# A change to a kernel

A Trainium2 kernel in Tile for eight cores. Each change is traced through the code before it is run; then its result is given, and at the end why.

## The inputs

From the reference program:

~~~python
kernel_name = 'mk_sandwich_d1_jaxref_r8_f4ca7e'
~~~

The reference program's inputs, by name, type and shape, before any split over the cores:

~~~text
L0_attn_x: bfloat16 [8, 512, 128]
L0_attn_w_q: bfloat16 [16, 64, 128]
L0_attn_w_k: bfloat16 [16, 64, 128]
L0_attn_w_v: bfloat16 [16, 64, 128]
L0_attn_w_o: bfloat16 [1024, 128]
L0_ffn_wqkv: bfloat16 [2, 128, 1536]
L0_ffn_q_scale: bfloat16 [2, 64]
L0_ffn_k_scale: bfloat16 [2, 64]
L0_ffn_wo: bfloat16 [2, 512, 128]
L0_ffn_ln_g: bfloat16 [2, 128]
L0_ffn_ln_b: bfloat16 [2, 128]
L0_ffn_w1: bfloat16 [2, 128, 682]
L0_ffn_b1: bfloat16 [2, 682]
L0_ffn_w2: bfloat16 [2, 341, 128]
L0_ffn_b2: bfloat16 [2, 128]
~~~

## The kernel

This version passes the check below. Lines that stand in the diff are not repeated here, as marked.

~~~python
import math
import numpy as np
import ml_dtypes
import concourse.bass as bass
from concourse import mybir
BF = mybir.dt.bfloat16
F32 = mybir.dt.float32
AF = mybir.ActivationFunctionType
OP = mybir.AluOpType
AX = mybir.AxisListType
T = 512
HID = 341
SET_E = "natural_log_exp_and_others"
SET_G = "gelu_and_others"
def input_shard_spec():
    return {"L0_attn_x": (("core_a", "core_b", "hbm"), None, None)}
def _const_mats():
    eye = np.eye(128, dtype=np.float64)
    cen = eye - 1.0 / 128
    cl = cen.copy()
    cl[64:] = 0
    cu = cen.copy()
    cu[:64] = 0
    ones = np.full((128, 128), 1.0 / 128)
    brow = np.zeros((128, 128))
    brow[0] = 1
    brow[32] = 1
    blk = np.zeros((128, 2))
    blk[:64, 0] = 1
    blk[64:, 1] = 1
    key = np.arange(128)[:, None]
    q = np.arange(64)[None, :]
# ... lines 33 to 42 stand in the diff
    half = np.arange(0, dh, 2, dtype=np.float32)
    inv = (1.0 / 10000.0 ** (half / dh)).astype(np.float32)
    t = np.arange(T, dtype=np.float32)
    fr = t[:, None] * inv[None, :]
    fr = np.concatenate([fr, fr], axis=-1).astype(np.float64)
    base = ((half + 0.4 * dh) / (1.4 * dh)).astype(np.float64)
    power = (t.astype(np.float64) - T // 2) / 32.0
    sc = base[None, :] ** power[:, None]
    sc = np.concatenate([sc, sc], axis=-1)
    sgn = np.where(np.arange(dh) < 32, -1.0, 1.0)
    a = np.stack([np.cos(fr) * sc, np.cos(fr) / sc], axis=1)
    b = np.stack([np.sin(fr) * sc * sgn, np.sin(fr) / sc * sgn], axis=1)
    a = a.reshape(4, 128, 2, 64).transpose(1, 0, 2, 3).reshape(128, 512)
    b = b.reshape(4, 128, 2, 64).transpose(1, 0, 2, 3).reshape(128, 512)
    return np.concatenate([a, b], axis=1).astype(np.float32)
def kernel(tc, ins, outs):
    nc = tc.nc
    PS = bass.MemoryType.PSUM
    x = ins["L0_attn_x"]
    out = outs[0]
    ca, cb = _const_mats()
    ca_d = nc.inline_tensor(ca, name="const_a")
    cb_d = nc.inline_tensor(cb, name="const_b")
    rope_d = nc.inline_tensor(_rope_tables(), name="const_rope")
# ... lines 67 to 77 stand in the diff
            ld = nc.scalar.preload_act_table_set(table)
            for i in phase["insts"]:
                tc.add_manual_dep(ld.ins, i.ins.name, nosync, reason="table order")
            phase["load"], phase["insts"] = ld, []
        def act(o, i, f, **kw):
            r = nc.scalar.activation(o, i, f, **kw)
            if phase["load"] is not None:
                tc.add_manual_dep(r.ins, phase["load"].ins.name, nosync, reason="table order")
            phase["insts"].append(r)
            return r
        def M(name="psm"):
            return psM.tile([128, 512], F32, name=name, tag="M")
        xT = cst.tile([128, T], BF, name="xT")
        wT = [cst.tile([128, 1024], BF, name=f"w{i}T") for i in range(3)]
        cat = cst.tile([128, ca_d.shape[1]], BF, name="cat")
        cbt = cst.tile([128, cb_d.shape[1]], BF, name="cbt")
        rope = cst.tile([128, 2, 4, 2, 64], F32, name="rope")
        nc.scalar.dma_start(out=cat[:], in_=ca_d[:, :])
        nc.sync.dma_start_transpose(out=xT[:].unsqueeze(1), in_=x[0])
        for wt, nm in zip(wT, ("L0_attn_w_q", "L0_attn_w_k", "L0_attn_w_v")):
            nc.sync.dma_start_transpose(out=wt[:].unsqueeze(1), in_=ins[nm][:, :, :].flatten_outer_dims())
        new_phase(SET_E)
        eye = cat[:, 0:128]
        cen = cat[:, 128:256]
        ones = cat[:, 256:384]
        blk = cat[:, 384:386]
# ... lines 104 to 118 stand in the diff
        b1z = cst.tile([128, 2, 6, 128], BF, name="b1z")
        V1 = cst.tile([128, 4, 16, 65], BF, name="V1")
# ... lines 121 to 173 stand in the diff
        xn = cst.tile([128, T], BF, name="xn")
        QT = cst.tile([128, 8, T], BF, name="QT")
        KT = cst.tile([128, 8, T], BF, name="KT")
        OT = cst.tile([128, 8, T], BF, name="OT")
# ... lines 178 to 183 stand in the diff
            dps = M("xps")
# ... lines 185 to 257 stand in the diff
                    for j in range(2):
                        for par in range(2):
                            hl = 2 * j + par
                            nc.tensor.matmul(
                                O[:, hl * 65:hl * 65 + 65],
                                lhsT=P[:, par, bi, j, :],
                                rhs=V1[:, kb, 4 * qd + hl, :],
# ... lines 265 to 293 stand in the diff
                o = 32 * hf
                s2 = qk_s[:, l, :, 32 - o:64 - o].unsqueeze(1).to_broadcast([128, 4, 2, 32])
                nc.gpsimd.tensor_tensor(tabB[:, l, :, :, o:o + 32], rope[:, 1, :, :, o:o + 32], s2, OP.mult)
        def prep_ffn(l):
            if l == 0:
                nc.vector.tensor_copy(vecf[:], vecs[:])
            for ag in range(2):
                dst = w1g[:, l, 3 * ag:3 * ag + 3].rearrange("p a b -> p (a b)")[:, 0:HID]
                nc.gpsimd.tensor_scalar(dst, w1[:, l, ag * HID:(ag + 1) * HID], vecf[:, 0, l:l + 1], None, OP.mult)
                bps = M("b1ps")
                nc.tensor.matmul(bps[0:1, 0:HID], lhsT=vecs[:, 1, l:l + 1], rhs=w1[:, l, ag * HID:(ag + 1) * HID], start=True, stop=True)
                full = wk.tile([1, HID], F32, name="b1full")
                nc.vector.tensor_tensor(full[:], bps[0:1, 0:HID], b1r[:, l, ag * HID:(ag + 1) * HID], OP.add)
# ... lines 307 to 320 stand in the diff
            ap = M("aps")
            for p in range(8):
                nc.tensor.matmul(ap[:, :n], lhsT=wo1c[:, p, :], rhs=OT[:, p, cs], start=(p == 0), stop=(p == 7))
            rs = ln_rs(ap[:, :n], n)
# ... lines 325 to 421 stand in the diff
                p = M("gp")
                for ci in range(3):
                    s = slice(ci * 128, (ci + 1) * 128)
                    nc.tensor.matmul(p[:, s], lhsT=b1z[:, l, 3 * ag + ci], rhs=brow, start=True, stop=False)
                    nc.tensor.matmul(p[:, s], lhsT=w1g[:, l, 3 * ag + ci], rhs=hn[:], start=False, stop=True)
# ... lines 427 to 494 stand in the diff
~~~

## The check

Each version is built for the chip and then run in the instruction-level simulator with its race detector on. The run must end, and the outputs must be finite and agree with the reference within bounds. A version can fail by a data race, a semaphore race, a deadlock, NaN or inf, wrong values, a read of memory that it has not written, or a refusal by the build. The simulator fills memory that was never written with NaN and refuses most reads of bytes that still belong to an earlier tile. Tile gives a tile its slot at its first write; tiles of one tag take their slots in the order in which the code first writes them, while other ready work may be reordered; a deadlock over slots is found when the kernel is built. The race detector takes semaphore waits and drains, with what follows from them, as order. Queue order serves between TensorE's matmuls and transposes, except in the row-tile case below; on another engine it does not order a compute instruction's write after an earlier compute instruction's read, whatever the distance. It also counts as data races, when nothing orders them, two engines on one PSUM bank and 32-partition quadrant, reads included; two matmuls from different row tiles of one tiling mode into one bank and quadrant; and two Pool instructions in which different Q7 cores both read or both write the same 16 partitions, the cores being counted from each operand's start partition. A wait on an engine's compute instruction covers its earlier compute instructions. Most reads of SBUF or PSUM bytes last written under another tensor's name are refused, padding included.

## Change 1, to the kernel above

~~~diff
--- before.py
+++ after.py
@@ -33,10 +33,14 @@
     ok = (key - q >= 0) & (key - q <= 64)
     m = np.where(ok, 0.0, -1e30)
     m_first = np.where(ok & (key >= 64), 0.0, -1e30)
-    std = np.concatenate([m, m] * 2, axis=1)
-    first = np.concatenate([m_first, m] * 2, axis=1)
+    std = np.concatenate([m, m] * 4, axis=1)
+    first = np.concatenate([m_first, m] * 4, axis=1)
+    el = eye.copy()
+    el[64:] = 0
+    eu = eye.copy()
+    eu[:64] = 0
     a = np.concatenate([eye, cen, ones, blk], axis=1)
-    b = np.concatenate([cl, cu, brow, std, first], axis=1)
+    b = np.concatenate([cl, cu, brow, std, first, el, eu], axis=1)
     return a.astype(ml_dtypes.bfloat16), b.astype(ml_dtypes.bfloat16)
 def _rope_tables():
     dh = 64
@@ -67,11 +71,9 @@
     nosync = mybir.DependencyInfo(mybir.DependencyClass.NoSync, mybir.DependencyReason.DATA)
     with (
         tc.tile_pool(name="cst", bufs=1) as cst,
-        tc.tile_pool(name="wk", bufs=3) as wk,
+        tc.tile_pool(name="wk", bufs=4) as wk,
         tc.tile_pool(name="pp", bufs=6) as pp,
-        tc.tile_pool(name="psS", bufs=2, space=PS) as psS,
-        tc.tile_pool(name="psO", bufs=1, space=PS) as psO,
-        tc.tile_pool(name="psM", bufs=3, space=PS) as psM,
+        tc.tile_pool(name="psM", bufs=8, space=PS) as psM,
     ):
         phase = {"load": None, "insts": []}
         def new_phase(table):
@@ -104,15 +106,16 @@
         cen_l = cbt[:, 0:128]
         cen_u = cbt[:, 128:256]
         brow = cbt[:, 256:384]
-        m_std = cbt[:, 384:640]
-        m_first = cbt[:, 640:896]
+        m_std = cbt[:, 384:896]
+        m_first = cbt[:, 896:1408]
+        eye_l = cbt[:, 1408:1536]
+        eye_u = cbt[:, 1536:1664]
         wqkv = cst.tile([128, 2, 1536], BF, name="wqkv")
         qk_s = cst.tile([128, 2, 2, 64], BF, name="qk_s")
         wo1 = cst.tile([128, 8, 128], BF, name="wo1")
-        woz = cst.tile([128, 2, 2, 4, 128], BF, name="woz")
+        wo = cst.tile([128, 2, 4, 128], BF, name="wo")
         w1 = cst.tile([128, 2, 2 * HID], BF, name="w1")
-        w2z = cst.tile([128, 2, 2, 3, 128], BF, name="w2z")
-        w2f = cst.tile([128, 3, 128], BF, name="w2f")
+        w2 = cst.tile([128, 2, 3, 128], BF, name="w2")
         b1r = cst.tile([1, 2, 2 * HID], BF, name="b1r")
         vecs = cst.tile([128, 3, 2], BF, name="vecs")
         w1g = cst.tile([128, 2, 6, 128], BF, name="w1g")
@@ -121,53 +124,44 @@
         VO = cst.tile([128, 2, 4, 8, 65], BF, name="VO")
         VE = cst.tile([128, 2, 4, 8, 65], BF, name="VE")
         QK = cst.tile([128, 2, 8, 64 + T], BF, name="QK")
-        OTL = cst.tile([128, 2, 4, T + 2], BF, name="OTL")
-        UT = cst.tile([128, 2, 3, T + 2], BF, name="UT")
-        XS0 = cst.tile([128, T + 1], BF, name="XS0")
+        OTL = cst.tile([128, 2, 4, T], BF, name="OTL")
+        UT = cst.tile([128, 2, 3, T], BF, name="UT")
+        XS = [cst.tile([128, T + 1], BF, name=f"XS{i}") for i in range(4)]
         eps = cst.tile([128, 1], F32, name="eps")
         lnb = cst.tile([128, 1], F32, name="lnb")
         nc.vector.memset(eps[:], 1e-5)
+        mhalf = cst.tile([128, 2], F32, name="mhalf")
+        nc.vector.memset(mhalf[:], -0.5)
         nc.vector.memset(lnb[:], 0.5 * 17 * math.log(2.0))
         nc.gpsimd.memset(V1[:, :, :, 64:65], 1.0)
-        nc.gpsimd.memset(woz[:, :, 0, :, 64:128], 0.0)
-        nc.gpsimd.memset(woz[:, :, 1, :, 0:64], 0.0)
-        nc.gpsimd.memset(w2z[:], 0.0)
-        nc.gpsimd.memset(w2f[:, 2], 0.0)
-        nc.vector.memset(XS0[:], 0.0)
+        nc.gpsimd.memset(w2[64:128, :, 2], 0.0)
+        for t_ in XS:
+            nc.gpsimd.memset(t_[:], 0.0)
         nc.vector.memset(b1z[:], 0.0)
-        nc.vector.memset(w1g[:], 0.0)
+        nc.vector.memset(w1g[:, :, 2:6:3, 85:128], 0.0)
         sp = nc.sync.dma_start
+        sp(out=wo1[:], in_=ins["L0_attn_w_o"][:, :].rearrange("(k p) d -> p k d", p=128))
         sp(out=wqkv[:, 0], in_=ins["L0_ffn_wqkv"][0])
-        sp(out=wo1[:], in_=ins["L0_attn_w_o"][:, :].rearrange("(k p) d -> p k d", p=128))
         sp(out=cbt[:], in_=cb_d[:, :])
         sp(out=rope[:].rearrange("p a b c d -> p (a b c d)"), in_=rope_d[:, :])
         for i, nm in enumerate(("L0_ffn_q_scale", "L0_ffn_k_scale")):
             sp(out=qk_s[:, :, i, :], in_=ins[nm][:, :].partition_broadcast(128))
-        with nc.allow_non_contiguous_dma(reason="small vectors and half rows"):
+        with nc.allow_non_contiguous_dma(reason="small vectors"):
+            sp(out=wo[:], in_=ins["L0_ffn_wo"][:, :, :].rearrange("l (k p) d -> p l k d", p=128))
+            for i, nm in enumerate(("L0_ffn_ln_g", "L0_ffn_ln_b", "L0_ffn_b2")):
+                sp(out=vecs[:, i, :], in_=ins[nm][:, :].rearrange("l p -> p l"), allow_slow_non_contiguous=True)
+            sp(out=w1[:], in_=ins["L0_ffn_w1"][:, :, :].rearrange("l c n -> c l n"))
+            sp(out=b1r[:], in_=ins["L0_ffn_b1"][:, :].unsqueeze(0))
             for l in range(2):
-                if l == 1:
-                    sp(out=wqkv[:, 1], in_=ins["L0_ffn_wqkv"][1])
-                for h in range(2):
-                    c = slice(64 * h, 64 * h + 64)
-                    sp(out=woz[:, l, h, :, c], in_=ins["L0_ffn_wo"][l].rearrange("(k p) d -> p k d", p=128)[:, :, c])
-                if l == 0:
-                    for i, nm in enumerate(("L0_ffn_ln_g", "L0_ffn_ln_b", "L0_ffn_b2")):
-                        sp(out=vecs[:, i, :], in_=ins[nm][:, :].rearrange("l p -> p l"), allow_slow_non_contiguous=True)
-                    sp(out=w1[:], in_=ins["L0_ffn_w1"][:, :, :].rearrange("l c n -> c l n"))
-                    sp(out=b1r[:], in_=ins["L0_ffn_b1"][:, :].unsqueeze(0))
-                    for h in range(2):
-                        c = slice(64 * h, 64 * h + 64)
-                        sp(out=w2z[:, l, h, 0:2, c], in_=ins["L0_ffn_w2"][l][0:256].rearrange("(k p) d -> p k d", p=128)[:, :, c])
-                        sp(out=w2z[:85, l, h, 2, c], in_=ins["L0_ffn_w2"][l][256:341][:, c])
-                else:
-                    sp(out=w2f[:, 0:2], in_=ins["L0_ffn_w2"][l][0:256].rearrange("(k p) d -> p k d", p=128))
-                    sp(out=w2f[:85, 2], in_=ins["L0_ffn_w2"][l][256:341])
+                sp(out=w2[:, l, 0:2], in_=ins["L0_ffn_w2"][l][0:256].rearrange("(k p) d -> p k d", p=128))
+            sp(out=w2[:85, :, 2], in_=ins["L0_ffn_w2"][:, 256:341].rearrange("l p d -> p l d"))
+            sp(out=wqkv[:, 1], in_=ins["L0_ffn_wqkv"][1])
         def ln_rs(dps, n):
             sq = wk.tile([128, 256], BF, name="lnsq")
             nc.scalar.activation(sq[:, :n], dps, AF.Square)
             vps = M("varps")
             nc.tensor.matmul(vps[:, :n], lhsT=ones, rhs=sq[:, :n], start=True, stop=True)
-            rs = wk.tile([128, 256], F32, name="lnrs", bufs=4)
+            rs = wk.tile([128, 256], F32, name="lnrs")
             act(rs[:, :n], vps[:, :n], AF.Ln, bias=eps[:])
             act(rs[:, :n], rs[:, :n], AF.Exp, scale=-0.5)
             return rs
@@ -178,6 +172,16 @@
         RL = cst.tile([128, 16 + 16, 4], F32, name="RL")
         x1 = cst.tile([128, T], BF, name="x1")
         x1n = cst.tile([128, 4, 128], BF, name="x1n")
+        vecf = cst.tile([128, 3, 2], F32, name="vecf")
+        wo1c = cst.tile([128, 8, 128], BF, name="wo1c")
+        wsum = cst.tile([128, 8], F32, name="wsum")
+        tabA = cst.tile([128, 2, 4, 2, 64], BF, name="tabA")
+        tabB = cst.tile([128, 2, 4, 2, 64], BF, name="tabB")
+        w2c = cst.tile([128, 3, 128], BF, name="w2c")
+        w2s = cst.tile([128, 3], F32, name="w2s")
+        mine = cst.tile([128, 4, 128], BF, name="mine")
+        every = [cst.tile([128, 8, 256], BF, name=f"every{h}") for h in range(2)]
+        st = {"proj": [0, 0], "att": [0] * 4, "step": [0] * 4, "prep": 0}
         def project(h):
             c0 = 256 * h
             cs = slice(c0, c0 + 256)
@@ -185,73 +189,77 @@
             nc.tensor.matmul(dps[:, :256], lhsT=cen, rhs=xT[:, cs], start=True, stop=True)
             rs = ln_rs(dps[:, :256], 256)
             nc.vector.tensor_tensor(xn[:, cs], dps[:, :256], rs[:, :256], OP.mult)
-            k = 0
-            def qk(qd):
-                nonlocal k
+            yield
+            k = h
+            for qd in range(4):
                 for dst, w in ((QT, wT[0]), (KT, wT[1])):
                     ps = M("qkps")
                     p3 = ps[:].rearrange("p (a t) -> p a t", a=2)
                     for i in range(2):
                         p = 2 * qd + i
                         nc.tensor.matmul(p3[:, i, :], lhsT=w[:, p * 128:(p + 1) * 128], rhs=xn[:, cs], start=True, stop=True)
+                    k += 1
                     if k % 2 == 0 and h == 0:
                         nc.scalar.activation(dst[:, 2 * qd:2 * qd + 2, cs], p3, AF.Copy)
                     else:
                         nc.vector.tensor_copy(dst[:, 2 * qd:2 * qd + 2, cs], p3)
-                    k += 1
-            def v(c, i):
-                nonlocal k
-                ps = M("vps")
-                nc.tensor.matmul(ps[:], lhsT=xn[:, c * 128:(c + 1) * 128], rhs=wT[2][:, i * 512:(i + 1) * 512], start=True, stop=True)
-                src = ps[:].rearrange("p (b d) -> p b d", d=64)
-                if k % 2 == 0 and h == 0:
-                    nc.scalar.activation(V1[:, c, 8 * i:8 * i + 8, 0:64], src, AF.Copy)
-                else:
-                    nc.vector.tensor_copy(V1[:, c, 8 * i:8 * i + 8, 0:64], src)
-                k += 1
-            for qd in range(4):
-                qk(qd)
-                v(2 * h + qd % 2, qd // 2)
-        def norm_O(O, idx):
+                if qd % 2 == 0:
+                    i = qd // 2
+                    for c in (2 * h, 2 * h + 1):
+                        ps = M("vps")
+                        nc.tensor.matmul(ps[:], lhsT=xn[:, c * 128:(c + 1) * 128], rhs=wT[2][:, i * 512:(i + 1) * 512], start=True, stop=True)
+                        src = ps[:].rearrange("p (b d) -> p b d", d=64)
+                        if c == 0:
+                            nc.scalar.activation(V1[:, c, 8 * i:8 * i + 8, 0:64], src, AF.Copy)
+                        else:
+                            nc.vector.tensor_copy(V1[:, c, 8 * i:8 * i + 8, 0:64], src)
+                st["proj"][h] = qd + 1
+                yield
+        def norm_O(O, idx, on):
             o3 = O[:, 0:260].rearrange("p (b d) -> p b d", d=65)
             rl = RL[:, idx, :]
             nc.vector.reciprocal(rl.unsqueeze(2), o3[:, :, 64:65])
-            on = wk.tile([128, 256], BF, name="on", bufs=4)
             nc.vector.tensor_tensor(
-                on[:].rearrange("p (b d) -> p b d", d=64), o3[:, :, 0:64],
+                on.rearrange("p (b d) -> p b d", d=64), o3[:, :, 0:64],
                 rl.unsqueeze(2).to_broadcast([128, 4, 64]), OP.mult,
             )
-            tp = psM.tile([128, 2, 128], BF, name="otps", tag="M")
-            for i in range(2):
+        def transposed(on, n):
+            tp = psM.tile([128, n, 128], BF, name="otps", tag="M")
+            for i in range(n):
                 nc.tensor.transpose(tp[:, i, :], on[:, i * 128:(i + 1) * 128], eye)
             return tp
-        def attn1(c):
-            cs = slice(c * 128, (c + 1) * 128)
-            for qd in range(4):
+        quads = [(c, qd) for c in range(4) for qd in range(4)]
+        def attn_lane():
+            while quads:
+                c, qd = quads.pop(0)
+                while st["proj"][0] <= qd or (c >= 2 and st["proj"][1] <= qd):
+                    yield
+                cs = slice(c * 128, (c + 1) * 128)
                 blocks = list(range(c, -1, -1))
                 groups = [blocks[i:i + 2] for i in range(0, len(blocks), 2)]
                 Ps = []
                 for g in groups:
-                    S = psS.tile([128, 2, 512], F32, name="S", tag="S")
+                    S = [M("Se"), M("So")]
                     n = len(g)
                     for bi, kb in enumerate(g):
                         for j in range(2):
                             for par in range(2):
                                 r0 = par * 64
                                 nc.tensor.matmul(
-                                    S[:, par, (bi * 2 + j) * 128:(bi * 2 + j + 1) * 128],
+                                    S[par][:, (bi * 2 + j) * 128:(bi * 2 + j + 1) * 128],
                                     lhsT=KT[r0:r0 + 64, 2 * qd + j, kb * 128:(kb + 1) * 128],
                                     rhs=QT[r0:r0 + 64, 2 * qd + j, cs],
                                     start=True, stop=True,
                                 )
                     P = pp.tile([128, 2, 2, 2, 128], BF, name="P")
-                    act(P[:, :, 0:n].rearrange("p a b j q -> p a (b j q)"), S[:, :, 0:n * 256], AF.Exp, scale=0.125)
-                    if g[0] == c:
-                        for par in range(2):
+                    for par in range(2):
+                        act(P[:, par, 0:n].rearrange("p b j q -> p (b j q)"), S[par][:, 0:n * 256], AF.Exp, scale=0.125)
+                        if g[0] == c:
                             pv = P[:, par, 0]
                             nc.gpsimd.affine_select(pv, pv, pattern=[[0, 2], [1, 128]], compare_op=OP.is_ge, fill=0.0, base=0, channel_multiplier=-1)
                     Ps.append((g, P))
-                O = psO.tile([128, 512], F32, name="O", tag="O")
+                    yield
+                O = M("O")
                 order = [(kb, bi, P) for g, P in Ps for bi, kb in enumerate(g)]
                 order = order[1:] + order[:1]
                 for ki, (kb, bi, P) in enumerate(order):
@@ -265,29 +273,13 @@
                                 start=(ki == 0 and hl == 0), stop=(ki == len(order) - 1),
                                 skip_group_check=True,
                             )
-                tp = norm_O(O, 4 * c + qd)
+                on = wk.tile([128, 256], BF, name="on")
+                norm_O(O, 4 * c + qd, on[:])
+                yield
+                tp = transposed(on, 2)
                 nc.vector.tensor_copy(OT[:, 2 * qd:2 * qd + 2, cs], tp[:])
-        project(0)
-        attn1(0)
-        attn1(1)
-        project(1)
-        vecf = cst.tile([128, 3, 2], F32, name="vecf")
-        wo1c = cst.tile([128, 8, 128], BF, name="wo1c")
-        wsum = cst.tile([128, 8], F32, name="wsum")
-        tabA = cst.tile([128, 2, 4, 2, 64], BF, name="tabA")
-        tabB = cst.tile([128, 2, 4, 2, 64], BF, name="tabB")
-        w2c = cst.tile([128, 3, 128], BF, name="w2c")
-        w2s = cst.tile([128, 3], F32, name="w2s")
-        def prep0():
-            nc.vector.tensor_reduce(wsum[:], wo1[:], AX.X, OP.add)
-            nc.vector.tensor_scalar(wsum[:], wsum[:], 1.0 / 128, None, OP.mult)
-            nc.vector.tensor_tensor(wo1c[:], wo1[:], wsum[:].unsqueeze(2).to_broadcast([128, 8, 128]), OP.subtract)
-            nc.gpsimd.memset(VO[:, :, :, :, 64:65], 1.0)
-            nc.gpsimd.memset(VE[0:64, :, 0], 0.0)
-            nc.gpsimd.memset(QK[:, :, :, 0:64], 0.0)
-            for t_ in (OTL, UT):
-                nc.gpsimd.memset(t_[:, :, :, 0:1], 0.0)
-                nc.gpsimd.memset(t_[:, :, :, T + 1:T + 2], 0.0)
+                st["att"][c] += 1
+                yield
         def prep_tab(l):
             nc.gpsimd.tensor_tensor(tabA[:, l], rope[:, 0], qk_s[:, l].unsqueeze(1).to_broadcast([128, 4, 2, 64]), OP.mult)
             for hf in range(2):
@@ -307,14 +299,44 @@
                 bz = b1z[:, l, 3 * ag:3 * ag + 3].rearrange("p a b -> p (a b)")
                 nc.vector.tensor_copy(bz[0:1, 0:HID], full[:])
                 nc.vector.tensor_tensor(bz[32:33, 0:HID], full[:], bz[0:1, 0:HID], OP.subtract)
-        def prep_w2c():
-            nc.vector.tensor_reduce(w2s[:], w2f[:], AX.X, OP.add)
+                yield
+        def prep():
+            while st["proj"][1] < 1:
+                yield
+            nc.gpsimd.memset(VO[:, :, :, :, 64:65], 1.0)
+            nc.gpsimd.memset(VE[0:64, :, 0], 0.0)
+            nc.gpsimd.memset(QK[:, :, :, 0:64], 0.0)
+            nc.vector.tensor_reduce(wsum[:], wo1[:], AX.X, OP.add)
+            nc.vector.tensor_scalar(wsum[:], wsum[:], 1.0 / 128, None, OP.mult)
+            yield
+            nc.gpsimd.tensor_tensor(wo1c[:], wo1[:], wsum[:].unsqueeze(2).to_broadcast([128, 8, 128]), OP.subtract)
+            prep_tab(0)
+            while st["att"][2] < 2:
+                yield
+            yield from prep_ffn(0)
+            st["prep"] = 1
+            yield from prep_ffn(1)
+            prep_tab(1)
+            st["prep"] = 2
+            nc.vector.tensor_reduce(w2s[:], w2[:, 1], AX.X, OP.add)
             nc.vector.tensor_scalar(w2s[:], w2s[:], 1.0 / 128, None, OP.mult)
-            nc.vector.tensor_tensor(w2c[:], w2f[:], w2s[:].unsqueeze(2).to_broadcast([128, 3, 128]), OP.subtract)
-        prep0()
-        prep_tab(0)
-        attn1(2)
-        attn1(3)
+            yield
+            nc.gpsimd.tensor_tensor(w2c[:], w2[:, 1], w2s[:].unsqueeze(2).to_broadcast([128, 3, 128]), OP.subtract)
+            yield
+            for u in range(4):
+                while st["step"][u] < 4:
+                    yield
+                x1p = psM.tile([128, 128], BF, name="x1p", tag="M")
+                h, j = divmod(u, 2)
+                while st["step"][2 * h + 1] < 4:
+                    yield
+                nc.tensor.transpose(x1p[:], x1[:, 256 * h + j:256 * h + 256:2], eye)
+                nc.vector.tensor_copy(x1n[:, u], x1p[:])
+                yield
+        def skew(dst, u, f):
+            for hp in range(2):
+                r = slice(64 * hp, 64 * hp + 64)
+                f(dst[r, u * 128 + hp:u * 128 + hp + 128], r)
         def resid1(u):
             cs = slice(u * 128, (u + 1) * 128)
             n = 128
@@ -325,97 +347,113 @@
             t1 = wk.tile([128, 128], BF, name="t1")
             nc.vector.tensor_tensor(t1[:], ap[:, :n], rs[:, :n], OP.mult)
             nc.vector.tensor_tensor(x1[:, cs], t1[:], xT[:, cs], OP.add)
+            yield
             dps = M("dps")
             nc.tensor.matmul(dps[:, :n], lhsT=cen, rhs=x1[:, cs], start=True, stop=True)
             rs = ln_rs(dps[:, :n], n)
-            for hp in range(2):
-                r = slice(64 * hp, 64 * hp + 64)
-                nc.vector.tensor_tensor(XS0[r, u * 128 + hp:u * 128 + hp + n], dps[r, :n], rs[r, :n], OP.mult)
-        def local_attn(l, u, XS, XA):
-            cs = slice(u * 128, (u + 1) * 128)
+            skew(XS[0], u, lambda o, r: nc.vector.tensor_tensor(o, dps[r, :n], rs[r, :n], OP.mult))
+            yield
+        def local_attn(l, u, X, XA):
+            c0 = u * 128
+            cs = slice(c0, c0 + 128)
+            SQ = wk.tile([128, 8, 128], BF, name="SQ")
+            for i in range(2):
+                sqp = M("sqp")
+                for b in range(4):
+                    col = i * 512 + b * 128
+                    nc.tensor.matmul(sqp[:, b * 128:(b + 1) * 128], lhsT=wqkv[:, l, col:col + 128], rhs=X[:, cs], start=True, stop=True)
+                nc.scalar.activation(SQ[:, 4 * i:4 * i + 4].rearrange("p a t -> p (a t)"), sqp[:], AF.Square)
+            yield
             vp = M("vp")
-            nc.tensor.matmul(vp[:], lhsT=XS[:, cs], rhs=wqkv[:, l, 1024:1536], start=True, stop=True)
+            nc.tensor.matmul(vp[:], lhsT=X[:, cs], rhs=wqkv[:, l, 1024:1536], start=True, stop=True)
+            ssp = M("ssp")
+            for b in range(8):
+                nc.tensor.matmul(ssp[:, 2 * b:2 * b + 2], lhsT=SQ[:, b, :], rhs=blk, start=True, stop=True)
+            rn = wk.tile([128, 16], F32, name="rn")
+            nc.vector.tensor_scalar(rn[:], ssp[:, 0:16], 1e-24, None, OP.max)
+            act(rn[:], rn[:], AF.Ln, scale=float(2 ** 17))
+            act(rn[:], rn[:], AF.Exp, scale=-0.5, bias=lnb[:])
             nc.scalar.activation(VO[:, l, u, :, 0:64], vp[:].rearrange("p (h d) -> p h d", d=64), AF.Copy)
             nc.sync.dma_start(out=VE[64:128, l, u], in_=VO[0:64, l, u])
             if u < 3:
                 nc.sync.dma_start(out=VE[0:64, l, u + 1], in_=VO[64:128, l, u])
-            for hh in range(2):
-                sqp = M("sqp")
-                for b in range(4):
-                    col = (b // 2) * 512 + (2 * hh + b % 2) * 128
-                    nc.tensor.matmul(sqp[:, b * 128:(b + 1) * 128], lhsT=wqkv[:, l, col:col + 128], rhs=XS[:, cs], start=True, stop=True)
-                SQ = wk.tile([128, 4, 128], BF, name="SQ")
-                nc.scalar.activation(SQ[:].rearrange("p a t -> p (a t)"), sqp[:], AF.Square)
+            yield
+            ms = []
+            for i in range(2):
                 qp = M("qp")
-                for i in range(2):
-                    nc.tensor.matmul(qp[:, i * 256:(i + 1) * 256], lhsT=XS[:, cs], rhs=wqkv[:, l, i * 512 + hh * 256:i * 512 + hh * 256 + 256], start=True, stop=True)
-                for b in range(4):
-                    nc.tensor.matmul(sqp[:, 2 * b:2 * b + 2], lhsT=SQ[:, b, :], rhs=blk, start=True, stop=True)
-                rn = wk.tile([128, 8], F32, name="rn", bufs=4)
-                nc.vector.tensor_scalar(rn[:], sqp[:, 0:8], 1e-24, None, OP.max)
-                act(rn[:], rn[:], AF.Ln, scale=float(2 ** 17))
-                act(rn[:], rn[:], AF.Exp, scale=-0.5, bias=lnb[:])
+                nc.tensor.matmul(qp[:], lhsT=X[:, cs], rhs=wqkv[:, l, i * 512:(i + 1) * 512], start=True, stop=True)
                 qn = wk.tile([128, 8, 64], BF, name="qn")
-                nc.vector.tensor_tensor(qn[:], qp[:].rearrange("p (a d) -> p a d", d=64), rn[:].unsqueeze(2).to_broadcast([128, 8, 64]), OP.mult)
-                q4 = qn[:].rearrange("p (a h) d -> p a h d", a=2)
-                m1 = wk.tile([128, 2, 4, 64], BF, name="m1")
-                m2 = wk.tile([128, 2, 4, 64], BF, name="m2")
-                nc.vector.tensor_tensor(m1[:], q4, tabA[:, l, u].unsqueeze(2).to_broadcast([128, 2, 4, 64]), OP.mult)
+                nc.vector.tensor_tensor(qn[:], qp[:].rearrange("p (a d) -> p a d", d=64), rn[:, 8 * i:8 * i + 8].unsqueeze(2).to_broadcast([128, 8, 64]), OP.mult)
+                m1 = wk.tile([128, 8, 64], BF, name="m1")
+                m2 = wk.tile([128, 8, 64], BF, name="m2")
+                nc.vector.tensor_tensor(m1[:], qn[:], tabA[:, l, u, i].unsqueeze(1).to_broadcast([128, 8, 64]), OP.mult)
                 for hf in range(2):
                     o = 32 * hf
-                    nc.vector.tensor_tensor(m2[:, :, :, o:o + 32], q4[:, :, :, 32 - o:64 - o], tabB[:, l, u, :, o:o + 32].unsqueeze(2).to_broadcast([128, 2, 4, 32]), OP.mult)
+                    nc.vector.tensor_tensor(m2[:, :, o:o + 32], qn[:, :, 32 - o:64 - o], tabB[:, l, u, i, o:o + 32].unsqueeze(1).to_broadcast([128, 8, 32]), OP.mult)
+                ms.append((m1, m2))
+                if i == 0:
+                    yield
+            yield
+            for i in range(2):
                 tp = M("tp")
-                m1f = m1[:].rearrange("p a h d -> p (a h d)")
-                m2f = m2[:].rearrange("p a h d -> p (a h d)")
+                m1f = ms[i][0][:].rearrange("p h d -> p (h d)")
+                m2f = ms[i][1][:].rearrange("p h d -> p (h d)")
                 for b in range(4):
                     s = slice(b * 128, (b + 1) * 128)
                     nc.tensor.matmul(tp[:, s], lhsT=m1f[:, s], rhs=eye, start=True, stop=False)
                     nc.tensor.matmul(tp[:, s], lhsT=m2f[:, s], rhs=eye, start=False, stop=True)
-                nc.scalar.activation(QK[:, l, 4 * hh:4 * hh + 4, 64 + u * 128:64 + (u + 1) * 128], tp[:].rearrange("p (b t) -> p b t", b=4), AF.Copy)
-                S = psS.tile([128, 2, 512], F32, name="SL", tag="S")
-                for par in range(2):
-                    nc.tensor.matmul(S[:, par, 0:256], lhsT=eye, rhs=(m_first if u == 0 else m_std), start=True, stop=False, skip_group_check=True)
-                for j in range(2):
-                    for w in range(2):
-                        for par in range(2):
-                            r0 = par * 64
-                            q0 = u * 128 + w * 64
-                            nc.tensor.matmul(
-                                S[:, par, (j * 2 + w) * 64:(j * 2 + w + 1) * 64],
-                                lhsT=QK[r0:r0 + 64, l, 4 * hh + 2 + j, q0:q0 + 128],
-                                rhs=QK[r0:r0 + 64, l, 4 * hh + j, 64 + q0:128 + q0],
-                                start=False, stop=True, skip_group_check=True,
-                            )
-                P = pp.tile([128, 2, 2, 2, 64], BF, name="PL", bufs=4)
-                act(P[:].rearrange("p a j w q -> p a (j w q)"), S[:, :, 0:256], AF.Exp, scale=8.0)
-                O = psO.tile([128, 512], F32, name="OL", tag="O")
+                nc.scalar.activation(QK[:, l, 4 * i:4 * i + 4, 64 + c0:64 + c0 + 128], tp[:].rearrange("p (b t) -> p b t", b=4), AF.Copy)
+            yield
+            P = pp.tile([128, 2, 4, 2, 64], BF, name="PL", bufs=3)
+            S = [M("Se"), M("So")]
+            for par in range(2):
+                nc.tensor.matmul(S[par][:], lhsT=eye, rhs=(m_first if u == 0 else m_std), start=True, stop=False, skip_group_check=True)
+            for j in range(4):
+                for w in range(2):
+                    for par in range(2):
+                        r0 = par * 64
+                        q0 = c0 + w * 64
+                        nc.tensor.matmul(
+                            S[par][:, (j * 2 + w) * 64:(j * 2 + w + 1) * 64],
+                            lhsT=QK[r0:r0 + 64, l, 4 + j, q0:q0 + 128],
+                            rhs=QK[r0:r0 + 64, l, j, 64 + q0:128 + q0],
+                            start=False, stop=True, skip_group_check=True,
+                        )
+            for par in range(2):
+                act(P[:, par].rearrange("p j w q -> p (j w q)"), S[par][:], AF.Exp, scale=8.0)
+            yield
+            on = wk.tile([128, 512], BF, name="onl")
+            for hh in range(2):
+                O = M("OL")
                 for w in (1, 0):
                     for j in range(2):
                         for par in range(2):
                             hl = 2 * j + par
                             nc.tensor.matmul(
                                 O[w * 64:(w + 1) * 64, hl * 65:hl * 65 + 65],
-                                lhsT=P[:, par, j, w, :],
+                                lhsT=P[:, par, 2 * hh + j, w, :],
                                 rhs=(VO if w else VE)[:, l, u, 4 * hh + hl, :],
                                 start=(hl == 0), stop=True, skip_group_check=True,
                             )
-                t4 = norm_O(O, 16 + 8 * l + 2 * u + hh)
-                nc.vector.tensor_copy(OTL[:, l, 2 * hh:2 * hh + 2, 1 + u * 128:1 + (u + 1) * 128], t4[:])
-            c0, n = u * 128, 128 + (u == 3)
+                norm_O(O, 16 + 8 * l + 2 * u + hh, on[:, hh * 256:(hh + 1) * 256])
+            yield
+            t4 = transposed(on, 4)
+            nc.vector.tensor_copy(OTL[:, l, :, cs], t4[:])
+            yield
             yp = M("yp")
-            nc.tensor.matmul(yp[:, :n], lhsT=eye, rhs=XS[:, c0:c0 + n], start=True, stop=False)
+            n = 128
+            nc.tensor.matmul(yp[:, :n], lhsT=eye_l, rhs=X[:, cs], start=True, stop=False)
+            nc.tensor.matmul(yp[:, :n], lhsT=eye_u, rhs=X[:, c0 + 1:c0 + 129], start=False, stop=False)
             for p in range(4):
-                for hp in range(2):
-                    nc.tensor.matmul(yp[:, :n], lhsT=woz[:, l, hp, p, :], rhs=OTL[:, l, p, 1 - hp + c0:1 - hp + c0 + n], start=False, stop=(p == 3 and hp == 1))
-            nc.vector.tensor_copy(XA[:, c0:c0 + n], yp[:, :n])
-        def ffn_norm(l, u, XA):
+                nc.tensor.matmul(yp[:, :n], lhsT=wo[:, l, p, :], rhs=OTL[:, l, p, cs], start=False, stop=(p == 3))
+            skew(XA, u, lambda o, r: nc.vector.tensor_copy(o, yp[r, :n]))
+            yield
+        def ffn_norm(l, u, XA, hn):
             cs = slice(u * 128, (u + 1) * 128)
             dps = M("fps")
             nc.tensor.matmul(dps[:, :128], lhsT=cen, rhs=XA[:, cs], start=True, stop=True)
             rs = ln_rs(dps[:, :128], 128)
-            hn = wk.tile([128, 128], BF, name="hn", bufs=4)
             nc.vector.tensor_tensor(hn[:], dps[:, :128], rs[:, :128], OP.mult)
-            return hn
         def ffn_gate(l, u, hn):
             ps = []
             for ag in (1, 0):
@@ -427,68 +465,101 @@
                 ps.append(p)
             g = wk.tile([128, 384], BF, name="g")
             act(g[:], ps[0][:, 0:384], AF.Gelu)
-            nc.vector.tensor_tensor(UT[:, l, :, 1 + u * 128:1 + (u + 1) * 128], ps[1][:, 0:384].rearrange("p (a t) -> p a t", a=3), g[:].rearrange("p (a t) -> p a t", a=3), OP.mult)
+            nc.vector.tensor_tensor(UT[:, l, :, u * 128:(u + 1) * 128], ps[1][:, 0:384].rearrange("p (a t) -> p a t", a=3), g[:].rearrange("p (a t) -> p a t", a=3), OP.mult)
         def ffn_out(u, XA, XN):
-            c0, n = u * 128, 128 + (u == 3)
+            c0, n = u * 128, 128
+            cs = slice(c0, c0 + 128)
             yp = M("y2")
-            nc.tensor.matmul(yp[:, :n], lhsT=eye, rhs=XA[:, c0:c0 + n], start=True, stop=False)
+            nc.tensor.matmul(yp[:, :n], lhsT=eye_l, rhs=XA[:, cs], start=True, stop=False)
+            nc.tensor.matmul(yp[:, :n], lhsT=eye_u, rhs=XA[:, c0 + 1:c0 + 129], start=False, stop=False)
             for ci in range(3):
-                for hp in range(2):
-                    nc.tensor.matmul(yp[:, :n], lhsT=w2z[:, 0, hp, ci, :], rhs=UT[:, 0, ci, 1 - hp + c0:1 - hp + c0 + n], start=False, stop=(ci == 2 and hp == 1))
-            nc.vector.tensor_scalar(XN[:, c0:c0 + n], yp[:, :n], vecf[:, 2, 0:1], None, OP.add)
-            if u == 0:
-                nc.vector.memset(XN[64:128, 0:1], 0.0)
-        XA0 = cst.tile([128, T + 1], BF, name="XA0")
-        XN0 = cst.tile([128, T + 1], BF, name="XN0")
-        XA1 = cst.tile([128, T + 1], BF, name="XA1")
+                nc.tensor.matmul(yp[:, :n], lhsT=w2[:, 0, ci, :], rhs=UT[:, 0, ci, cs], start=False, stop=(ci == 2))
+            skew(XN, u, lambda o, r: nc.vector.tensor_scalar(o, yp[r, :n], vecf[r, 2, 0:1], None, OP.add))
         XB = cst.tile([128, T + 1], BF, name="XB")
-        for u in range(4):
-            resid1(u)
-            local_attn(0, u, XS0, XA0)
-        prep_ffn(0)
-        prep_ffn(1)
-        prep_tab(1)
-        prep_w2c()
-        hns = [ffn_norm(0, u, XA0) for u in range(4)]
-        for u in range(4):
-            x1p = psM.tile([128, 128], BF, name="x1p", tag="M")
-            nc.tensor.transpose(x1p[:], x1[:, u * 128:(u + 1) * 128], eye)
-            nc.vector.tensor_copy(x1n[:, u], x1p[:])
-        new_phase(SET_G)
-        for u in range(4):
-            ffn_gate(0, u, hns[u])
-            ffn_out(u, XA0, XN0)
-        new_phase(SET_E)
-        hns = []
-        for u in range(4):
-            local_attn(1, u, XN0, XA1)
-            hns.append(ffn_norm(1, u, XA1))
-            c0, n = u * 128, 128 + (u == 3)
-            nc.gpsimd.tensor_scalar(XB[:, c0:c0 + n], XA1[:, c0:c0 + n], vecf[:, 2, 1:2], None, OP.add)
-        new_phase(SET_G)
-        for u in range(4):
-            ffn_gate(1, u, hns[u])
-        new_phase(SET_E)
-        mine = cst.tile([128, 4, 128], BF, name="mine")
-        every = cst.tile([128, 8, 512], BF, name="every")
-        for u in range(4):
+        nc.gpsimd.memset(XB[:], 0.0)
+        hns = {}
+        def gates(l, h):
+            new_phase(SET_G)
+            for u in (2 * h, 2 * h + 1):
+                ffn_gate(l, u, hns[l, u])
+            if (l, h) != (1, 1):
+                new_phase(SET_E)
+        def final(h):
             fp = M("fp")
-            c0 = u * 128
-            nc.tensor.matmul(fp[:, :128], lhsT=XB[:, c0:c0 + 128], rhs=cen_l, start=True, stop=False)
-            nc.tensor.matmul(fp[:, :128], lhsT=XB[:, c0 + 1:c0 + 129], rhs=cen_u, start=False, stop=False)
-            for ci in range(3):
-                nc.tensor.matmul(fp[:, :128], lhsT=UT[:, 1, ci, 1 + c0:129 + c0], rhs=w2c[:, ci, :], start=False, stop=(ci == 2))
-            scr = wk.tile([128, 128], BF, name="scr")
-            var = wk.tile([128, 1], F32, name="fvar", bufs=4)
-            nc.scalar.activation(scr[:], fp[:, :128], AF.Square, accum_out=var[:])
-            act(var[:], var[:], AF.Ln, scale=1.0 / 128, bias=eps[:])
-            act(var[:], var[:], AF.Exp, scale=-0.5)
-            nc.vector.scalar_tensor_tensor(mine[:, u, :], fp[:, :128], var[:], x1n[:, u, :], OP.mult, OP.add)
-        with tc.collective(replica_groups=[list(range(8))], shared_outs=[every[:]], sems=1) as cc:
-            (recv,) = cc.sems
-            cc.remote_dma_broadcast_einops(every[:], mine[:].rearrange("p j d -> p (j d)"), remote_sem=recv, repeat="R p f -> S p R f")
-            cc.wait_inc(recv, 16, acquire=[every[:]])
-        e4 = every[:].rearrange("p r (u d) -> p r u d", u=4)
-        o4 = out[:, :, :].rearrange("r (u p) d -> p r u d", p=128)
-        for r in range(8):
-            (nc.sync if r % 2 else nc.scalar).dma_start(out=o4[:, r], in_=e4[:, r])
+            b0 = 256 * h
+            var = wk.tile([128, 2], F32, name="fvar")
+            for j in range(2):
+                s = slice(j * 128, (j + 1) * 128)
+                nc.tensor.matmul(fp[:, s], lhsT=XB[:, b0 + j:b0 + 256:2], rhs=cen_l, start=True, stop=False)
+                nc.tensor.matmul(fp[:, s], lhsT=XB[:, b0 + 1 + j:b0 + 257:2], rhs=cen_u, start=False, stop=False)
+                for ci in range(3):
+                    nc.tensor.matmul(fp[:, s], lhsT=UT[:, 1, ci, b0 + j:b0 + 256:2], rhs=w2c[:, ci, :], start=False, stop=(ci == 2))
+                scr = wk.tile([128, 128], BF, name="scr")
+                nc.scalar.activation(scr[:], fp[:, s], AF.Square, accum_out=var[:, j:j + 1])
+            nc.gpsimd.tensor_scalar(var[:], var[:], 1.0 / 128, 1e-5, OP.mult, OP.add)
+            nc.gpsimd.tensor_tensor(var[:], var[:], mhalf[:], OP.pow)
+            for j in range(2):
+                s = slice(j * 128, (j + 1) * 128)
+                nc.vector.scalar_tensor_tensor(mine[:, 2 * h + j, :], fp[:, s], var[:, j:j + 1], x1n[:, 2 * h + j, :], OP.mult, OP.add)
+        def tile_lane(u):
+            while st["att"][u] < 4:
+                yield
+            yield from resid1(u)
+            for l in range(2):
+                X, XA = XS[2 * l], XS[2 * l + 1]
+                yield from local_attn(l, u, X, XA)
+                while st["prep"] < l + 1:
+                    yield
+                hn = wk.tile([128, 128], BF, name="hn", bufs=8)
+                hns[l, u] = hn
+                ffn_norm(l, u, XA, hn)
+                if l == 1:
+                    skew(XB, u, lambda o, r: nc.gpsimd.tensor_scalar(o, XA[r, u * 128 + r.start // 64:u * 128 + r.start // 64 + 128], vecf[r, 2, 1:2], None, OP.add))
+                ready.add((l, u))
+                yield
+                while (l, u // 2) not in gated:
+                    yield True
+                if l == 0:
+                    ffn_out(u, XA, XS[2])
+                yield
+        ready, gated = set(), set()
+        def gate_lane():
+            for l, h in ((0, 0), (0, 1), (1, 0), (1, 1)):
+                while not {(l, 2 * h), (l, 2 * h + 1)} <= ready:
+                    yield
+                gates(l, h)
+                gated.add((l, h))
+                yield
+        def run(lanes):
+            live = list(lanes)
+            rounds = 0
+            while live:
+                rounds += 1
+                assert rounds < 2000, st
+                for g in list(live):
+                    try:
+                        next(g)
+                    except StopIteration:
+                        live.remove(g)
+        def counted(u):
+            g = tile_lane(u)
+            while True:
+                if u and st["step"][u - 1] <= st["step"][u]:
+                    yield
+                    continue
+                before = st["att"][u]
+                try:
+                    r = next(g)
+                except StopIteration:
+                    st["step"][u] = 10 ** 6
+                    return
+                if before == 4 and not r:
+                    st["step"][u] += 1
+                yield
+        run([project(0), attn_lane(), attn_lane(), project(1), counted(0), counted(1), counted(2), counted(3), gate_lane(), prep()])
+        with tc.collective(replica_groups=[list(range(8))], shared_outs=[e[:] for e in every], sems=2) as cc:
+            for h in range(2):
+                final(h)
+                cc.remote_dma_broadcast_einops(every[h][:], mine[:, 2 * h:2 * h + 2].rearrange("p j d -> p (j d)"), remote_sem=cc.sems[h], repeat="R p f -> S p R f")
+                cc.wait_inc(cc.sems[h], 16, acquire=[every[h][:]])
+                nc.sync.dma_start(out=out[:, 256 * h:256 * h + 256, :].rearrange("r (p j) d -> p r (j d)", j=2), in_=every[h][:])
~~~

### Trace

1. The hunks in diff order.
   - Constants: masks widened to 512 columns; `el`, `eu` appended to `b`.
   - Pools: `wk` 4; `psS`, `psO` gone; `psM` 8, one tag "M".
   - Weights: `woz`, `w2z`, `w2f` become `wo`, `w2`; `XS` is four tiles; `OTL`, `UT` lose their pad columns; memsets change, among them `nc.gpsimd.memset(w2[64:128, :, 2], 0.0)`; the loads are reordered.
   - `project`, attention, `prep`, `resid1`, `local_attn` and the FFN become generators driven by `run`.
   - The output: even/odd token rows, `pow` on Pool, two broadcasts with two semaphores.

2. Constant columns: 384 for `cl`, `cu`, `brow`; 384+512=896; 896+512=1408; 1536; 1664. The slices `m_std`, `m_first`, `eye_l`, `eye_u` match. A mask of eight 64-column blocks fits `(j * 2 + w) * 64` with j in 0..3, and `[m_first, m] * 4` puts `m_first` on w=0. This closes.

3. PSUM: eight tiles of tag "M", at most 2 KiB each, take all eight banks. Can code order hold a ninth? Each M tile is read before the generator yields: `Se`/`So` by `act`, `O` by `norm_O`, `vp` and `ssp` in their step, `tp` by the Copy. No early release depends on a later M tile, beyond the `varps` that `ln_rs` writes right after its input tile. The row tiles r0=0 and r0=64 write `S[0]` and `S[1]`, separate banks, and a bank is reused only after its ScalarE reader. This closes.

4. Padding. The 341 columns fill chunks 0 and 1 and 85 of chunk 2, so `w1g[:, :, 2:6:3, 85:128]` names exactly chunks 2 and 5. `w2[64:128, :, 2]` is zeroed before the DMA to `w2[:85, :, 2]`, leaving rows 85..127 zero. `VE[0:64, :, 0]`, the ones in `VO` and the `QK` pad are written by `prep` in round 2. No NaN source appears.

5. Skew algebra. `skew` writes rows 0..63 at t and rows 64..127 at t+1. `eye_l` on `X[:, cs]` plus `eye_u` on `X[:, c0 + 1:c0 + 129]` undoes that, so `wo` and `w2` may use unshifted `OTL` and `UT`. Column 0 of rows 64..127 stays zero by the XS memsets. Column c0+128 of rows 0..63 meets zero weights and is finite. The values agree with the shifted form.

6. Can a later tile lane overtake an earlier one and read stale `QK`, `VE` or `XS`? By hand: proj[0] reaches 1 in round 2 and 4 in round 5; att[0]=4 in round 8, att[1]=4 in 14, att[2]=4 in 22, att[3]=4 in 30. Lane 0 does `resid1` in rounds 8 and 9, SQ in 10, the two qp steps in 12 and 13, and yp in 18. `prep` becomes 1 at the end of round 20, so lane 0 counts two idle steps in `while st["prep"] < l + 1`, and its `step` is inflated by two. Lane 1 starts in round 14 and finishes `ffn_norm` in 25; the gate for (0,0) runs in 25. From 26 both lanes advance one step per round, with lane 0 first in each. Despite the inflation, lane 1 draws level but not ahead. Lanes 2 and 3 meet at the (0,1) gate in round 41 and likewise run in order. The order of the reads holds.

7. Does `wk` with 4 slots deadlock on `m1`? Lanes 0 and 1 in level l=1 hold two each after round 30; lane 0 frees its pair in round 31. Lane 2 freed its pair in round 28 and lane 3 first needs one in 34. The peak is four of four. `SQ`, `rn`, `on` and `PL` (three slots, two lanes) stay below theirs. `hn` has eight slots for eight uses. No cycle.

8. Table phases. `gates` loads SET_G, runs Gelu, then returns to SET_E except after (1,1). After that only Square is issued in `final`, outside `act`, and the root is taken by `OP.pow` on Pool. This closes as far as order goes; the Trainium skill does not say whether Pool takes `pow`.

9. Output. `x1[:, 256 * h + j:256 * h + 256:2]` gives 128 tokens 256h+2p+j; the `XB` and `UT` slices give the same, and `r (p j) d -> p r (j d)` matches. Each broadcast has its own semaphore and its own `every[h]`; `final(1)` writes `mine[:, 2:4]` while the first broadcast reads `mine[:, 0:2]`. No semaphore is shared.

10. Pool instructions with a new start partition. The printed Pool work of the passing code starts at partition 0. Now the order is
   `nc.gpsimd.memset(V1[:, :, :, 64:65], 1.0)`
   `nc.gpsimd.memset(w2[64:128, :, 2], 0.0)`
   `for t_ in XS: nc.gpsimd.memset(t_[:], 0.0)`.
   With cores counted from the operand's start, the `w2` memset writes partitions 64..79 with core 0, up to 112..127 with core 3. The `V1` memset and the `XS` memsets write 64..79 with core 4 and 112..127 with core 7. Does anything order them? The tensors are disjoint, so no byte dependency exists; no semaphore or drain is written between them, and none of these memsets reads another's output. The Trainium skill's GPSIMD Engine Reference states that consecutive Pool instructions are not a barrier between the Q7 cores: a core goes on as soon as its own share is done. The check counts two Pool instructions in which different cores write the same 16 partitions as a data race. On the printed lines this pair matches, unless the builder adds a wait of its own, which the lines do not show.

11. The same question for the XB writes: `XB[r, ...]` with r=64..127 also uses cores 0 to 3. Its neighbours are better ordered, since `XA` comes through PE and VectorE after the `affine_select` results were consumed, and a wait on those covers earlier Pool work. In `final`, `var` follows the matmuls that read `XB`. These are less exposed than the start-up memsets.

12. Weighing. The algebra, slots, lane order and semaphores close. What remains open is the half-height Pool memset between full-height ones, met at the very start on every schedule that keeps those memsets adjacent. The forecast is a data race there, with a pass the alternative if Tile puts a wait between those Pool instructions or if the detector asks for shared bytes.

Verdict before the run: it fails with a data race (chance of passing: 45 in 100).

### Result

The version passed the check.

## Why change 1 passed

A near version read memory that it had not written, or went out of bounds:

~~~text
concourse.bass_interp.WorkerFailure: Worker process crashed during simulation: 1 (exit code 1), 2 (exit code 1), 3 (exit code 1), 4 (exit code 1), 5 (exit code 1), 6 (exit code 1), 7 (exit code 1), 8 (exit code 1)
Worker 1 raised RuntimeError: Attempt to read data for sbuf tensor XS1_136 (id: 30) accessed memory that's partially uninitialized
(The other workers' errors are in this exception's `raised`, and on stderr.)
~~~

From that version to this one:

~~~diff
--- before.py
+++ after.py
@@ -137,5 +137,5 @@
         nc.gpsimd.memset(w2[64:128, :, 2], 0.0)
         for t_ in XS:
-            nc.vector.memset(t_[64:128, 0:1], 0.0)
+            nc.gpsimd.memset(t_[:], 0.0)
         nc.vector.memset(b1z[:], 0.0)
         nc.vector.memset(w1g[:, :, 2:6:3, 85:128], 0.0)
@@ -477,4 +477,5 @@
             skew(XN, u, lambda o, r: nc.vector.tensor_scalar(o, yp[r, :n], vecf[r, 2, 0:1], None, OP.add))
         XB = cst.tile([128, T + 1], BF, name="XB")
+        nc.gpsimd.memset(XB[:], 0.0)
         hns = {}
         def gates(l, h):
~~~

The place easiest to break is the pair `lhsT=eye_l, rhs=X[:, cs]` and `lhsT=eye_u, rhs=X[:, c0 + 1:c0 + 129]`, which `ffn_out` repeats with `XA` for `X`. The second reads all 128 rows of column c0+128, but tile u's `skew` writes that column only in rows 64..127. Rows 0..63 come from tile u+1, or, at column 512, from no tile. Zero weights in `eye_u` do not cancel the read, and NaN times zero is NaN.

The line that keeps it right is `nc.gpsimd.memset(t_[:], 0.0)`. The near version cleared only `t_[64:128, 0:1]`, and its message names `XS1`. By hand, `ffn_out(1, ...)` runs in round 26 and reads column 256 of `XS[1]`, whose rows 0..63 tile 2 writes in round 32. The message gives no instruction, but of the reads of `XS[1]` only this one and that of `ffn_out(3, ...)`, at column 512, meet rows that the near version had not written. `XS[0]` escapes until column 512, because `resid1` of the next tile comes before `yp`.

`XB` needs its memset for the same reason. In `final`, `cen_u` reads rows 0..63 of column 512 and `cen_l` reads rows 64..127 of column 0, which no tile writes. A version without only that memset was not run.

The deciding rule, that an operand is read whole whatever its weights, comes from the check's statement and the message.

The trace in hindsight. Step 10 led to a wrong forecast, though its count of the cores is right. The check's rule names the same 16 partitions and asks for no shared bytes, so the `w2[64:128, :, 2]` memset beside those of `V1` and `XS` does match it. What was unsupported is the move from there to a failure: Tile places the waits itself, so a kernel that prints none may still have the order. The pass does not show what spared the pair.

A pair that also shares bytes is the `XB` memset and the later `XB[r, ...]` writes for r=64..127. Step 11 did not name the memset, but the shared bytes order this pair: Tile tracks write after write on `XB` and orders those writes behind the memset.

Step 5 came to the real risk but closed it with "is finite" and did not name the writer of rows 0..63 at column c0+128. The rounds of step 6 would have shown that at column 256 of `XS[1]` only the full memset supplies it in time; at column 512 no tile writes it at all. Step 8 left `pow` open; this run accepted it, and a chip was not run.

To carry over. When zero-weight matmuls replace zero-padded operands on a skewed buffer, list every row of each column read and name its writer before that read, the last column included. For two Pool instructions that put different cores on the same 16 partitions, look for a wait between them, and do not take disjoint tensors or the absence of a printed semaphore as the answer.
